# A change to a kernel

A Trainium2 kernel in raw Bass for eight cores. Each change is traced through the code before it is run; then its result is given, and at the end why.

## The inputs

From the reference program:

~~~python
kernel_name = 'mk_seq_preln_d1_jaxref_1024_cff915'
def setup_inputs(seed: int = 0):
    np.random.seed(seed)
    _w = jnp.asarray
    def _L0_attn_setup():
        import jax, jax.numpy as jnp
        import numpy as np
        B_SZ, T, D_MODEL, N_STATE = (4, 4096, 1024, 256)
        D_FF = (int(8 / 3 * D_MODEL) + 7) // 8 * 8
        EPS = 1e-06
        def _rmsnorm(x, w):
            rms = jnp.sqrt(jnp.mean(x * x, axis=-1, keepdims=True) + EPS)
            return x / rms * w
        key = jax.random.key(seed)
        ks = jax.random.split(key, 8)
        return {'x': jax.random.normal(ks[0], (B_SZ, T, D_MODEL), dtype=jnp.float32), 'log_lambda': jax.random.normal(ks[1], (N_STATE,), dtype=jnp.float32) * 0.5 + 3.0, 'B_w': jax.random.normal(ks[2], (N_STATE, D_MODEL), dtype=jnp.float32) / np.sqrt(D_MODEL), 'C_w': jax.random.normal(ks[3], (D_MODEL, N_STATE), dtype=jnp.float32) / np.sqrt(N_STATE), 'D_skip': jnp.zeros((D_MODEL,), dtype=jnp.float32), 'ssm_norm_w': jnp.ones((D_MODEL,), dtype=jnp.float32), 'ffn_norm_w': jnp.ones((D_MODEL,), dtype=jnp.float32), 'w1': jax.random.normal(ks[4], (D_FF, D_MODEL), dtype=jnp.float32) / np.sqrt(D_MODEL), 'w2': jax.random.normal(ks[5], (D_MODEL, D_FF), dtype=jnp.float32) / np.sqrt(D_FF), 'w3': jax.random.normal(ks[6], (D_FF, D_MODEL), dtype=jnp.float32) / np.sqrt(D_MODEL)}
    _L0_attn_in = _L0_attn_setup()
    def _L0_ffn_setup():
        import jax, jax.numpy as jnp
        import numpy as np
        EPS = 1e-05
        def rmsnorm(x):
            return x * jax.lax.rsqrt(jnp.mean(x * x, axis=-1, keepdims=True) + EPS)
        def act_quant(x):
            scale = 127.0 / jnp.clip(jnp.max(jnp.abs(x), axis=-1, keepdims=True), 1e-05)
            q = jnp.clip(jnp.round(x * scale), -128.0, 127.0) / scale
            return x + jax.lax.stop_gradient(q - x)
        def weight_quant(w):
            scale = 1.0 / jnp.clip(jnp.mean(jnp.abs(w)), 1e-05)
            q = jnp.clip(jnp.round(w * scale), -1.0, 1.0) / scale
            return w + jax.lax.stop_gradient(q - w)
        def bitlinear(x, w, b):
            xq = act_quant(rmsnorm(x))
            wq = weight_quant(w)
            return jnp.einsum('bsd,fd->bsf', xq, wq) + b
        key = jax.random.key(seed)
        k0, k1, k2 = jax.random.split(key, 3)
        B, S, D, F = (2, 8192, 1024, 4096)
        x = jax.random.normal(k0, (B, S, D), dtype=jnp.float32)
        w1 = jax.random.normal(k1, (F, D), dtype=jnp.float32) * (1.0 / np.sqrt(D))
        b1 = jnp.zeros((F,), dtype=jnp.float32)
        w2 = jax.random.normal(k2, (D, F), dtype=jnp.float32) * (1.0 / np.sqrt(F))
        b2 = jnp.zeros((D,), dtype=jnp.float32)
        return {'x': x, 'w1': w1, 'b1': b1, 'w2': w2, 'b2': b2}
    _L0_ffn_in = _L0_ffn_setup()
    _d = {
        "L0_attn_x": _L0_attn_in["x"],
        "L0_attn_log_lambda": _L0_attn_in["log_lambda"],
        "L0_attn_B_w": _L0_attn_in["B_w"],
        "L0_attn_C_w": _L0_attn_in["C_w"],
        "L0_attn_D_skip": _L0_attn_in["D_skip"],
        "L0_attn_ssm_norm_w": _L0_attn_in["ssm_norm_w"],
        "L0_attn_ffn_norm_w": _L0_attn_in["ffn_norm_w"],
        "L0_attn_w1": _L0_attn_in["w1"],
        "L0_attn_w2": _L0_attn_in["w2"],
        "L0_attn_w3": _L0_attn_in["w3"],
        "L0_ffn_w1": _L0_ffn_in["w1"],
        "L0_ffn_b1": _L0_ffn_in["b1"],
        "L0_ffn_w2": _L0_ffn_in["w2"],
        "L0_ffn_b2": _L0_ffn_in["b2"],
    }
    _x0 = _d["L0_attn_x"]
    _d["L0_attn_x"] = jax.random.normal(jax.random.fold_in(jax.random.key(seed), 1), (8, 4096, 1024), dtype=_x0.dtype)
    del _x0
    return _d
~~~

## The kernel

This version passes the check below. Parts that the changes do not touch are left out, as marked.

~~~python
import contextlib
import numpy as np
import concourse.bass as bass
import concourse.mybir as mybir
from concourse.bass_utils import run_bass_kernel_spmd
F32 = mybir.dt.float32
BF16 = mybir.dt.bfloat16
FP16 = mybir.dt.float16
FP8 = mybir.dt.float8e4
AF = mybir.ActivationFunctionType
ALU = mybir.AluOpType
AX = mybir.AxisListType
D = 1024
NST = 256
F1 = 2736
F2 = 4096
NC = D // 128
NF = 22
FSL = [(i * 128, min(128, F1 - i * 128)) for i in range(NF)]
GROUPS = [(0, 6), (6, 12), (12, 18), (18, 22)]
EPS_LN = 1e-5
EPS_S = 1e-6
EPS_BL = 1e-5
MAGIC = 12582912.0
HALF = 1536.0
PIECES = [(0, c * 128, j * 512) for c in range(8) for j in range(8)]
PIECES += [(1, c * 128, j * 512) for c in range(32) for j in range(2)]
NPC = len(PIECES)
NTQ = 2
class Waits:
    def __init__(self, e):
        self.e = e
        self.passed = {}
    def wait_ge(self, sem, value):
        if value > self.passed.get(sem.name, 0):
            self.passed[sem.name] = value
            self.e.wait_ge(sem, value)
def build(T=4096):
    TT = 256
    NT = T // TT
    NB = T // 128
    nc = bass.Bass("TRN2", target_bir_lowering=False)
    def dram(name, shape, dt, kind):
        return nc.dram_tensor(name, shape, dt, kind=kind)
# ... lines 45 to 59 left out
    out = dram("out", [T, D], F32, "ExternalOutput").ap()
    xqh = dram("xqh", [T, D], BF16, "Internal").ap()
    xoh = dram("xoh", [T, D], F32, "Internal").ap()
    f1h = dram("f1h", [D, F2], FP8, "Internal").ap()
    f2h = dram("f2h", [F2, D], FP8, "Internal").ap()
    FT = (f1T, f2T)
    FH = (f1h, f2h)
    rearr = lambda ap: ap.rearrange("(c p) t -> p c t", p=128)
    brow = lambda t, n: bass.AP(t, 0, [[0, 128], [1, n]])
    rows = lambda ap, k: ap[k * 128:(k + 1) * 128, :]
    es = contextlib.ExitStack()
    sem = lambda name: es.enter_context(nc.semaphore(name))
    sbA = lambda st, name, shape, dt: st.enter_context(nc.sbuf_tensor(name, shape, dt))
    psA = lambda name, shape: es.enter_context(nc.psum_tensor(name, shape, F32))
    IA = sbA(es, "IA", [128, NB], F32)
    SW = sbA(es, "SW", [128, 2], F32)
    NEGH = sbA(es, "NEGH", [128, 2], F32)
    NEG1 = sbA(es, "NEG1", [128, 1], F32)
    s1 = contextlib.ExitStack()
    w1sb = sbA(s1, "w1sb", [128, NC, F1], BF16)
    w3sb = sbA(s1, "w3sb", [128, NC, F1], BF16)
    ZT = sbA(s1, "ZT", [128, NC, TT], BF16)
    UT = sbA(s1, "UT", [128, NC, TT], BF16)
    bwsb = sbA(s1, "bwsb", [128, NC, NST], BF16)
    cwsb = sbA(s1, "cwsb", [128, 2, D], BF16)
    U = sbA(s1, "U", [128, D], BF16)
    Z = [sbA(s1, "Z%d" % b, [128, D], BF16) for b in range(2)]
    BUS = sbA(s1, "BUS", [128, 2, TT], F32)
    HSB = sbA(s1, "HSB", [128, 2, TT], BF16)
    GS = [sbA(s1, "GS%d" % i, [128, TT], BF16) for i in range(3)]
    GV = sbA(s1, "GV", [128, NF, TT], BF16)
    w2sb = sbA(s1, "w2sb", [128, NF, D], BF16)
    X = sbA(s1, "X", [128, 4, D], F32)
    Tb = [sbA(s1, "T%d" % b, [128, D], F32) for b in range(2)]
    Q = sbA(s1, "Q", [128, D], BF16)
    DP = sbA(s1, "DP", [128, D], F32)
    FNW = sbA(s1, "FNW", [128, D], F32)
    TQ = [sbA(s1, "TQ%d" % i, [128, 512], F32) for i in range(NTQ)]
    TM = sbA(s1, "TM", [128, 512], FP8)
    TO = [sbA(s1, "TO%d" % i, [128, 512], FP8) for i in range(2)]
    SUMS = sbA(s1, "SUMS", [128, NPC], F32)
    SM = sbA(s1, "SM", [128, 112], F32)
    spare = iter(range(0, 112, 2))
    def small(n):
        at = [next(spare) for _ in range((n + 1) // 2)][0]
        return SM[:, at:at + n]
    SUM2 = small(2)
    TH = small(4).rearrange("p (a b) -> p a b", a=2)
    LLS = small(2)
    SNWC = small(NC)
    STATE = small(2)
    STA, STE = [[small(12) for b in range(2)] for _ in range(2)]
    MVA, AR, AA, MVE = [[small(2) for b in range(2)] for _ in range(4)]
    NMA, MS, R3, NME, RE, MXE, GE = [[small(1) for b in range(2)] for _ in range(7)]
    ONES = TQ[0]
    s1.close()
    s2 = contextlib.ExitStack()
    f1q = sbA(s2, "f1q", [128, NC, F2], FP8)
# ... lines 118 to 120 left out
    XQT = [sbA(s2, "XQT%d" % i, [128, NC, 128], BF16) for i in range(3)]
    PRE = [sbA(s2, "PRE%d" % i, [128, 512], F32) for i in range(3)]
    SQJ = sbA(s2, "SQJ", [128, 512], BF16)
    MX8 = sbA(s2, "MX8", [128, 8], F32)
    MS8 = sbA(s2, "MS8", [128, 8], F32)
    SC = [sbA(s2, "SC%d" % i, [128, 1], F32) for i in range(2)]
    MR = sbA(s2, "MR", [128, 2], F32)
    R2 = sbA(s2, "R2", [128, 1], F32)
    G2 = sbA(s2, "G2", [128, 1], F32)
    IV = [sbA(s2, "IV%d" % i, [128, 1], F32) for i in range(2)]
    HQ = sbA(s2, "HQ", [128, F2], BF16)
    H = [sbA(s2, "H%d" % i, [128, F2], FP16) for i in range(2)]
    HQT = [sbA(s2, "HQT%d" % i, [128, F2 // 128, 128], BF16) for i in range(2)]
    XO = [sbA(s2, "XO%d" % i, [128, D], F32) for i in range(3)]
# ... lines 135 to 142 left out
    d_wg = [sem("d_wg%d" % g) for g in range(4)]
    d_w2 = [sem("d_w2%d" % h) for h in range(2)]
    d_x = [sem("d_x%d" % s) for s in range(4)]
    d_ut = sem("d_ut")
    d_zt = sem("d_zt")
    d_xo = [sem("d_xo%d" % s) for s in range(4)]
    d_xq = sem("d_xq")
    d_tq = [sem("d_tq%d" % i) for i in range(NTQ)]
    d_ts = [sem("d_ts%d" % i) for i in range(2)]
    a_set = sem("a_set")
    v_set = sem("v_set")
    g_set = sem("g_set")
    v_as = sem("v_as")
    v_w1, v_w2, v_w3, v_xr, v_z = [sem("v_" + k) for k in ("w1", "w2", "w3", "xr", "z")]
    v_sc = sem("v_sc")
# ... lines 158 to 162 left out
    v_q = sem("v_q")
    v_tm = sem("v_tm")
    v_tn = sem("v_tn")
    v_th = sem("v_th")
    a_u, a_hs, a_si, a_sq, a_v, a_abs = [sem("a_" + k) for k in
                                         ("u", "hs", "si", "sq", "v", "abs")]
    p_bu, p_y, p_val, p_o, p_th = [sem("p_" + k) for k in
                                           ("bu", "y", "val", "o", "th")]
    g_a, g_r3, g_e1, g_e2 = [sem("g_" + k) for k in ("a", "r3", "e1", "e2")]
# ... lines 172 to 181 left out
    a_h, a_hsq = sem("a_h"), sem("a_hsq")
    g_sc, g_c = sem("g_sc"), sem("g_c")
    NG = NF
    slot = lambda t, b: 2 * (t % 2) + b
    P1 = {t: range(32 * (t - 1), 32 * t) for t in range(1, 5)}
    P2 = {t: range(13 * (t - 5), min(13 * (t - 4), NPC)) for t in range(5, 15)}
    def piece(ap, i):
        _, r, c = PIECES[i]
        return ap[r:r + 128, c:c + 512]
    def sync_prog(e):
        q = Waits(e)
        def load_x(t, b):
            s = slot(t, b)
            if t >= 2:
                k = 2 * (t - 2) + b
                q.wait_ge(d_xo[s], 16 * (t // 2))
                q.wait_ge(v_es, 3 * (k + 1))
                q.wait_ge(a_v, k + 1)
            elif t == 1:
                q.wait_ge(a_set, NC)
            e.dma_start(out=X[:, s, :], in_=rows(x, 2 * t + b)).then_inc(d_x[s], 16)
        def store_xo(t, b):
            s = slot(t, b)
            q.wait_ge(v_ev, 2 * t + b + 1)
            e.dma_start(out=rows(xoh, 2 * t + b), in_=X[:, s, :]).then_inc(d_xo[s], 16)
        def store_xq(t, b):
            q.wait_ge(v_q, 2 * t + b + 1)
            e.dma_start(out=rows(xqh, 2 * t + b), in_=Q[:]).then_inc(d_xq, 16)
        def turn_u(t, b):
            q.wait_ge(a_u, 2 * t + b + 1)
            if t:
                q.wait_ge(p_bu, t)
            e.dma_start_transpose(out=UT[:, :, b * 128:(b + 1) * 128], in_=U[:]).then_inc(d_ut, 16)
        def turn_z(t, b):
            q.wait_ge(v_z, 2 * t + b + 1)
            if t:
                q.wait_ge(p_val, NG * t)
            e.dma_start_transpose(out=ZT[:, :, b * 128:(b + 1) * 128],
                                  in_=Z[b][:]).then_inc(d_zt, 16)
        for b in range(2):
            load_x(0, b)
        e.dma_start(out=X[:, 2:4, :], in_=rearr(bwT)).then_inc(d_bw, 16)
        for dst, src in ((SNWC[:], snwc), (LLS[:], ll), (DP[:], brow(dsk, D)),
                         (Tb[0][:], brow(snw, D)), (FNW[:], brow(fnw, D))):
            e.dma_start(out=dst, in_=src).then_inc(d_small, 16)
        for b in range(2):
# ... lines 228 to 230 left out
        for b in range(2):
            turn_z(0, b)
        for t in range(NT):
            for b in range(2):
                if t:
                    store_xo(t - 1, b)
                if t and t + 1 < NT:
                    load_x(t + 1, b)
            for b in range(2):
                if t:
                    store_xq(t - 1, b)
            if t == NT - 1:
                q.wait_ge(p_val, NG * NT)
                q.wait_ge(d_ts[0], 16 * (NPC // 2))
                q.wait_ge(d_ts[1], 16 * (NPC // 2))
                for g in range(8):
                    e.dma_start(out=f1q[:, :, g * 512:(g + 1) * 512],
                                in_=rearr(f1h)[:, :, g * 512:(g + 1) * 512]).then_inc(d_f1[g], 16)
            if t + 1 < NT:
                for b in range(2):
                    turn_u(t + 1, b)
                for b in range(2):
                    turn_z(t + 1, b)
        def turn_xq(i):
            q.wait_ge(d_xq, 16 * (i + 1))
            if i >= 3:
                q.wait_ge(p_m6, 8 * (i - 2))
            e.dma_start_transpose(out=XQT[i % 3][:], in_=rows(xqh, i)).then_inc(d_xqt[i % 3], 16)
        def load_xo(i):
            q.wait_ge(d_xo[i % 4], 16 * (i // 4 + 1))
            if i >= 3:
                q.wait_ge(d_out[i % 3], 16 * (i // 3))
            e.dma_start(out=XO[i % 3][:], in_=rows(xoh, i)).then_inc(d_x2[i % 3], 16)
        def turn_hq(i):
            q.wait_ge(v_hq, i + 1)
            if i >= 2:
                q.wait_ge(p_m7, 2 * (i - 1))
            e.dma_start_transpose(out=HQT[i % 2][:], in_=HQ[:]).then_inc(d_hqt, 16)
        def store_out(i):
            q.wait_ge(v_fin, 2 * (i + 1))
            e.dma_start(out=rows(out, i), in_=XO[i % 3][:]).then_inc(d_out[i % 3], 16)
        for i in range(2):
            turn_xq(i)
        e.dma_start(out=B1T[:], in_=brow(b1d, F2)).then_inc(d_b, 16)
        e.dma_start(out=B2T[:], in_=brow(b2d, D)).then_inc(d_b, 16)
        for b in range(2):
            store_xo(NT - 1, b)
        for g in range(4):
            e.dma_start(out=f2q[:, 8 * g:8 * (g + 1), :],
# ... lines 280 to 285 left out
        for b in range(2):
            store_xq(NT - 1, b)
        turn_hq(0)
        for i in range(NB):
# ... lines 290 to 298 left out
    def pool_prog(e):
        q = Waits(e)
        def group(g):
            f0, f1 = GROUPS[g]
            c0, c1 = f0 * 128, min(f1 * 128, F1)
            for w, wT in ((w1sb, w1T), (w3sb, w3T)):
                e.dma_start(out=w[:, :, c0:c1], in_=rearr(wT)[:, :, c0:c1]).then_inc(d_wg[g], 16)
        def stats_a(t, b):
# ... lines 307 to 319 left out
            q.wait_ge(g_a, 4 * k + 3)
            e.tensor_scalar(out=NMA[b][:], in0=MVA[b][:, 0:1], scalar1=AA[b][:, 0:1],
                            scalar2=-1.0, op0=ALU.mult, op1=ALU.mult).then_inc(g_a, 1)
        def stats_z(t, b):
            k = 2 * t + b
            q.wait_ge(a_sq, k + 1)
            if t:
                q.wait_ge(v_z, k - 1)
                q.wait_ge(g_r3, 2 * (k - 1))
            e.tensor_scalar(out=MS[b][:], in0=MS[b][:], scalar1=1.0, scalar2=EPS_S,
                            op0=ALU.mult, op1=ALU.add).then_inc(g_r3, 1)
            q.wait_ge(g_r3, 2 * k + 1)
            e.tensor_tensor(out=R3[b][:], in0=MS[b][:], in1=NEGH[:, 0:1],
                            op=ALU.pow).then_inc(g_r3, 1)
        def stats_e(t, b):
            k = 2 * t + b
            q.wait_ge(v_es, 3 * (k + 1))
            if t:
                q.wait_ge(a_v, k - 1)
                q.wait_ge(g_e2, 4 * (k - 1))
            e.tensor_scalar(out=NME[b][:], in0=MVE[b][:, 0:1], scalar1=-1.0, scalar2=0.0,
                            op0=ALU.mult, op1=ALU.add).then_inc(g_e1, 1)
            e.tensor_scalar(out=RE[b][:], in0=MVE[b][:, 1:2], scalar1=1.0 + EPS_BL,
                            scalar2=EPS_BL * EPS_LN, op0=ALU.mult, op1=ALU.add).then_inc(g_e1, 1)
            q.wait_ge(g_e1, 3 * k + 2)
            e.tensor_tensor(out=RE[b][:], in0=RE[b][:], in1=NEGH[:, 0:1],
                            op=ALU.pow).then_inc(g_e1, 1)
        def scale_e(t, b):
            k = 2 * t + b
            q.wait_ge(v_mx, k + 1)
            q.wait_ge(g_e1, 3 * (k + 1))
            if t:
                q.wait_ge(v_q1, k - 1)
            e.tensor_scalar(out=MXE[b][:], in0=MXE[b][:], scalar1=RE[b][:], scalar2=1e-5,
                            op0=ALU.mult, op1=ALU.max).then_inc(g_e2, 1)
            q.wait_ge(g_e2, 4 * k + 1)
            e.tensor_scalar(out=IA[:, k:k + 1], in0=MXE[b][:], scalar1=1.0 / 127.0, scalar2=0.0,
                            op0=ALU.mult, op1=ALU.add).then_inc(g_e2, 1)
            q.wait_ge(g_set, 3)
            e.tensor_tensor(out=GE[b][:], in0=MXE[b][:], in1=NEG1[:], op=ALU.pow).then_inc(g_e2, 1)
            q.wait_ge(g_e2, 4 * k + 3)
            e.tensor_scalar(out=GE[b][:], in0=GE[b][:], scalar1=RE[b][:], scalar2=127.0,
                            op0=ALU.mult, op1=ALU.mult).then_inc(g_e2, 1)
        def load_1(i):
            if i >= NTQ:
                q.wait_ge(a_abs, i - NTQ + 1)
            e.dma_start(out=TQ[i % NTQ][:], in_=piece(FT[PIECES[i][0]], i)).then_inc(
                d_tq[i % NTQ], 16)
        def load_2(i):
            if i >= NTQ:
                q.wait_ge(v_tn, i - NTQ + 1)
            else:
                q.wait_ge(p_th, 1)
            n = NPC + i
            e.dma_start(out=TQ[n % NTQ][:], in_=piece(FT[PIECES[i][0]], i)).then_inc(
                d_tq[n % NTQ], 16)
        def store_2(i):
            q.wait_ge(v_tn, i + 1)
            e.dma_start(out=piece(FH[PIECES[i][0]], i), in_=TO[i % 2][:]).then_inc(d_ts[i % 2], 16)
        e.memset(NEGH[:], -0.5).then_inc(g_set, 1)
        e.memset(SUMS[:], 0.0).then_inc(g_set, 1)
        e.memset(NEG1[:], -1.0).then_inc(g_set, 1)
# ... lines 382 to 392 left out
            stats_z(0, b)
        for h in range(2):
            e.dma_start(out=w2sb[:, 11 * h:11 * (h + 1), :],
                        in_=rearr(w2T)[:, 11 * h:11 * (h + 1), :]).then_inc(d_w2[h], 16)
        def pieces(t, n):
            for _ in range(n):
                if t in P1 and nxt[0] < P1[t].stop:
                    load_1(nxt[0])
                    nxt[0] += 1
                elif t in P2 and nxt[1] < P2[t].stop:
                    if nxt[1] >= NTQ:
                        store_2(nxt[1] - NTQ)
                    load_2(nxt[1])
                    nxt[1] += 1
        nxt = [0, 0]
        for t in range(NT):
            last = t + 1 == NT
            for fs in range(NF):
                if t in P1 or fs in (2, 6, 9):
                    pieces(t, 1)
                if t and fs == 0:
                    stats_e(t - 1, 1)
                if t and fs == 1:
                    scale_e(t - 1, 0)
                if t and fs == 5:
                    scale_e(t - 1, 1)
                if not last and fs == 4:
                    stats_a(t + 1, 0)
                if not last and fs == 8:
                    stats_a(t + 1, 1)
                if not last and fs == 19:
                    stats_z(t + 1, 0)
                if not last and fs == 21:
                    stats_z(t + 1, 1)
            pieces(t, 10)
            if t + 1 not in P2 and t in P2:
                for i in range(NPC - NTQ, NPC):
                    store_2(i)
            stats_e(t, 0)
        stats_e(NT - 1, 1)
        for b in range(2):
            scale_e(NT - 1, b)
        def scale_in(i):
            q.wait_ge(g_e2, 4 * (i + 1))
            q.wait_ge(v_th, 5)
            if i >= 2:
                q.wait_ge(v_pre, 8 * (i - 1))
            e.tensor_scalar(out=SC[i % 2][:], in0=IA[:, i:i + 1], scalar1=SW[:, 0:1], scalar2=1.0,
                            op0=ALU.mult, op1=ALU.mult).then_inc(g_sc, 1)
        def chain(i):
            n = 6 * i
            q.wait_ge(v_rd, 2 * (i + 1))
            e.tensor_scalar(out=R2[:], in0=MR[:, 1:2], scalar1=1.0 / F2, scalar2=EPS_BL,
                            op0=ALU.mult, op1=ALU.add).then_inc(g_c, 1)
            q.wait_ge(g_c, n + 1)
            e.tensor_tensor(out=R2[:], in0=R2[:], in1=NEGH[:, 0:1], op=ALU.pow).then_inc(g_c, 1)
            q.wait_ge(g_c, n + 2)
            e.tensor_scalar(out=MR[:, 0:1], in0=MR[:, 0:1], scalar1=R2[:], scalar2=1e-5,
                            op0=ALU.mult, op1=ALU.max).then_inc(g_c, 1)
            q.wait_ge(g_c, n + 3)
            if i:
                q.wait_ge(v_hf, i)
            e.tensor_tensor(out=G2[:], in0=MR[:, 0:1], in1=NEG1[:], op=ALU.pow).then_inc(g_c, 1)
            q.wait_ge(g_c, n + 4)
            e.tensor_scalar(out=G2[:], in0=G2[:], scalar1=R2[:], scalar2=127.0,
                            op0=ALU.mult, op1=ALU.mult).then_inc(g_c, 1)
            if i >= 2:
                q.wait_ge(v_fin, 2 * (i - 1))
            e.tensor_scalar(out=IV[i % 2][:], in0=MR[:, 0:1], scalar1=SW[:, 1:2],
                            scalar2=1.0 / 127.0, op0=ALU.mult, op1=ALU.mult).then_inc(g_c, 1)
        for i in range(2):
            scale_in(i)
        for i in range(NB):
            chain(i)
            if i + 2 < NB:
                scale_in(i + 2)
    def act_prog(e):
        q = Waits(e)
        q.wait_ge(d_small, 80)
        q.wait_ge(d_bw, 16)
        for c in range(NC):
            e.activation(out=bwsb[:, c, :], in_=X[:, 2:4, :].rearrange(
                "p a (c n) -> p (a c) n", c=4)[:, c, :], func=AF.Copy,
                scale=SNWC[:, c:c + 1]).then_inc(a_set, 1)
        e.activation(out=LLS[:], in_=LLS[:], func=AF.Sigmoid).then_inc(a_set, 1)
        def u(t, b):
            k = 2 * t + b
            q.wait_ge(g_a, 4 * (k + 1))
            if k:
                q.wait_ge(d_ut, 16 * k)
            e.activation(out=U[:], in_=X[:, slot(t, b), :], func=AF.Identity, bias=NMA[b][:],
                         scale=AA[b][:, 0:1]).then_inc(a_u, 1)
        def hs(t):
            q.wait_ge(v_sc, 3 * t + 2)
            if t:
                q.wait_ge(p_y, 2 * t)
            e.activation(out=HSB[:], in_=BUS[:], func=AF.Copy).then_inc(a_hs, 1)
        def square(t, b):
            k = 2 * t + b
            q.wait_ge(v_w3, k + 1)
            if t:
                q.wait_ge(d_zt, 32 * t)
                q.wait_ge(g_r3, 2 * (k - 1))
            e.activation(out=Z[b][:], in_=Tb[b][:], func=AF.Square, scale=1.0 / 32.0,
                         accum_out=MS[b][:]).then_inc(a_sq, 1)
        def silu(t, fs):
            n = NF * t + fs
            fsz = FSL[fs][1]
            q.wait_ge(p_val, n + 1)
            if n >= 3:
                q.wait_ge(v_gv, n - 2)
            e.activation(out=GS[n % 3][0:fsz, :], in_=psG[n % 3][0:fsz, 0:TT],
                         func=AF.Silu).then_inc(a_si, 1)
        def centre(t, b):
            k = 2 * t + b
            q.wait_ge(g_e1, 3 * k + 3)
            if t + 1 < NT:
                q.wait_ge(v_z, k + 3)
            e.activation(out=Tb[b][:], in_=X[:, slot(t, b), :], func=AF.Identity,
                         bias=NME[b][:], scale=1.0).then_inc(a_v, 1)
        def abs_pieces(t, n):
            for _ in range(n):
                if t in P1 and nxt[0] < P1[t].stop:
                    i = nxt[0]
                    q.wait_ge(d_tq[i % NTQ], 16 * (i // NTQ + 1))
                    q.wait_ge(g_set, 2)
                    if i:
                        q.wait_ge(a_abs, i)
                    e.activation(out=TQ[i % NTQ][:], in_=TQ[i % NTQ][:], func=AF.Abs,
                                 accum_out=SUMS[:, i:i + 1]).then_inc(a_abs, 1)
                    nxt[0] += 1
        for b in range(2):
            u(0, b)
        hs(0)
        for b in range(2):
            square(0, b)
        nxt = [0]
        for t in range(NT):
            last = t + 1 == NT
            for fs in range(NF):
                silu(t, fs)
                abs_pieces(t, 1)
                if t and fs == 2:
                    centre(t - 1, 1)
                if not last and fs == 8:
                    u(t + 1, 0)
                if not last and fs == 11:
                    u(t + 1, 1)
                if not last and fs == 16:
                    hs(t + 1)
                if not last and fs == 19:
                    square(t + 1, 0)
                if not last and fs == 21:
                    square(t + 1, 1)
            abs_pieces(t, 10)
            centre(t, 0)
        centre(NT - 1, 1)
        for i in range(NB):
            for g in range(8):
                n = 8 * i + g
                q.wait_ge(v_pre, n + 1)
                if i >= 2:
                    q.wait_ge(v_hq, i - 1)
                e.activation(out=H[i % 2][:, g * 512:(g + 1) * 512], in_=PRE[n % 3][:],
                             func=AF.Gelu).then_inc(a_h, 1)
                q.wait_ge(a_h, n + 1)
                if n:
                    q.wait_ge(a_hsq, n)
                if i:
                    q.wait_ge(v_rd, 2 * i)
                e.activation(out=SQJ[:], in_=H[i % 2][:, g * 512:(g + 1) * 512], func=AF.Square,
                             accum_out=MS8[:, g:g + 1]).then_inc(a_hsq, 1)
    def pe_prog(e):
        q = Waits(e)
        def bu(t):
            if t == 0:
                q.wait_ge(a_set, NC)
            else:
                q.wait_ge(v_sc, 3 * t - 1)
            if t == 6:
                q.wait_ge(v_th, 2)
            q.wait_ge(d_ut, 32 * (t + 1))
            for n in range(2):
                for c in range(NC):
                    mm = e.matmul(psBU[:, n * TT:(n + 1) * TT], bwsb[:, c, n * 128:(n + 1) * 128],
                                  UT[:, c, :], start=(c == 0), stop=(c == NC - 1))
            mm.then_inc(p_bu, 1)
        def y(t, b):
            if t == 0:
                q.wait_ge(d_cw, 16)
            q.wait_ge(a_hs, t + 1)
            if t >= 2:
                q.wait_ge(v_ev, 2 * (t - 2) + b + 1)
            for h in range(2):
                for n in range(2):
                    mm = e.matmul(psO[b][:, h * 512:(h + 1) * 512],
                                  HSB[:, n, b * 128:(b + 1) * 128],
                                  cwsb[:, n, h * 512:(h + 1) * 512], start=(n == 0), stop=(n == 1))
            mm.then_inc(p_y, 1)
        def gate_val(t, fs):
            n = NF * t + fs
            off, fsz = FSL[fs]
            if t == 0:
                for g in range(4):
                    if fs == GROUPS[g][0]:
                        q.wait_ge(d_wg[g], 32)
            q.wait_ge(d_zt, 32 * (t + 1))
            if n >= 3:
                q.wait_ge(v_gv, n - 2)
            for k, w in enumerate((w1sb, w3sb)):
                for c in range(NC):
                    mm = e.matmul(psG[n % 3][0:fsz, k * TT:(k + 1) * TT], w[:, c, off:off + fsz],
                                  ZT[:, c, :], start=(c == 0), stop=(c == NC - 1))
            mm.then_inc(p_val, 1)
# ... lines 607 to 625 left out
        for t in range(NT):
# ... lines 627 to 637 left out
            if t == 4:
                q.wait_ge(v_th, 2)
                e.matmul(psBU[:, 0:2], ONES[:, 0:128], SUM2[:], start=True,
                         stop=True).then_inc(p_th, 1)
        def up(i):
            q.wait_ge(d_xqt[i % 3], 16 * (i // 3 + 1))
            for g in range(8):
                n = 8 * i + g
                if i == 0:
                    q.wait_ge(d_f1[g], 16)
                    q.wait_ge(v_gv, NF * NT)
                if n >= 4:
                    q.wait_ge(v_pre, n - 3)
# ... lines 651 to 655 left out
        def dn(i):
            if i < 2:
                q.wait_ge(v_ev, 2 * (NT - 1) + i + 1)
            else:
                q.wait_ge(v_fin, 2 * (i - 1))
# ... lines 661 to 674 left out
    def dve_prog(e):
        q = Waits(e)
        def stats(t, b):
            k = 2 * t + b
            s = slot(t, b)
            q.wait_ge(d_x[s], 16 * (t // 2 + 1))
            if t:
                q.wait_ge(g_a, 4 * (k - 1))
                q.wait_ge(v_w2, k - 1)
                q.wait_ge(v_as, 3 * (k - 1))
            for h in range(2):
                e.bn_stats(out=STA[b][:, 6 * h:6 * h + 6], in_=X[:, s, h * 512:(h + 1) * 512]).then_inc(v_as, 1)
            q.wait_ge(v_as, 3 * k + 2)
            e.bn_aggr(out=MVA[b][:], in_=STA[b]).then_inc(v_as, 1)
        def skip_1(t, b):
            k = 2 * t + b
            q.wait_ge(g_a, 4 * (k + 1))
            q.wait_ge(v_set, 2)
            if t >= 2:
                q.wait_ge(v_q, k - 3)
            if t:
                q.wait_ge(v_z, k - 1)
            e.tensor_scalar(out=Tb[b][:], in0=DP[:], scalar1=AA[b][:, 0:1], scalar2=AA[b][:, 1:2],
                            op0=ALU.mult, op1=ALU.add).then_inc(v_w1, 1)
        def skip_2(t, b):
            k = 2 * t + b
            q.wait_ge(v_w1, k + 1)
            e.scalar_tensor_tensor(out=Tb[b][:], in0=X[:, slot(t, b), :], scalar=MVA[b][:, 0:1],
                                   in1=Tb[b][:], op0=ALU.subtract, op1=ALU.mult).then_inc(v_w2, 1)
        def scan(t):
            for n in range(2):
# ... lines 706 to 718 left out
        def add_y(t, b):
            k = 2 * t + b
            q.wait_ge(p_y, k + 1)
            q.wait_ge(v_w2, k + 1)
            e.tensor_tensor(out=Tb[b][:], in0=Tb[b][:], in1=psO[b][:], op=ALU.add).then_inc(v_w3, 1)
        def skip_x(t, b):
            k = 2 * t + b
            xs = X[:, slot(t, b), :]
            q.wait_ge(v_w3, k + 1)
            e.tensor_tensor(out=xs, in0=xs, in1=Tb[b][:], op=ALU.add).then_inc(v_xr, 1)
        def norm_z(t, b):
            k = 2 * t + b
            q.wait_ge(g_r3, 2 * (k + 1))
            q.wait_ge(d_small, 80)
            e.scalar_tensor_tensor(out=Z[b][:], in0=Tb[b][:], scalar=R3[b][:], in1=FNW[:],
                                   op0=ALU.mult, op1=ALU.mult).then_inc(v_z, 1)
        def gate_val(t, fs):
            n = NF * t + fs
            fsz = FSL[fs][1]
            q.wait_ge(a_si, n + 1)
            q.wait_ge(p_val, n + 1)
            if t:
                q.wait_ge(p_o, 2 * t)
            e.tensor_tensor(out=GV[0:fsz, fs, :], in0=GS[n % 3][0:fsz, :],
                            in1=psG[n % 3][0:fsz, TT:2 * TT], op=ALU.mult).then_inc(v_gv, 1)
        def add_out(t, b):
            k = 2 * t + b
            xs = X[:, slot(t, b), :]
            q.wait_ge(p_o, k + 1)
            q.wait_ge(v_xr, k + 1)
            e.tensor_tensor(out=xs, in0=xs, in1=psO[b][:], op=ALU.add).then_inc(v_ev, 1)
            q.wait_ge(v_ev, k + 1)
            if t:
                q.wait_ge(g_e1, 3 * (k - 1))
                q.wait_ge(v_es, 3 * (k - 1))
            for h in range(2):
                e.bn_stats(out=STE[b][:, 6 * h:6 * h + 6],
                           in_=X[:, slot(t, b), h * 512:(h + 1) * 512]).then_inc(v_es, 1)
            q.wait_ge(v_es, 3 * k + 2)
            e.bn_aggr(out=MVE[b][:], in_=STE[b]).then_inc(v_es, 1)
        def peak(t, b):
            k = 2 * t + b
            q.wait_ge(a_v, k + 1)
            if t:
                q.wait_ge(g_e2, 4 * (k - 1))
            e.tensor_reduce(out=MXE[b][:], in_=Tb[b][:], axis=AX.X, op=ALU.max,
                            apply_absolute_value=True).then_inc(v_mx, 1)
        def quant(t, b):
            k = 2 * t + b
            q.wait_ge(g_e2, 4 * (k + 1))
            e.tensor_scalar(out=Tb[b][:], in0=Tb[b][:], scalar1=GE[b][:], scalar2=MAGIC,
                            op0=ALU.mult, op1=ALU.add).then_inc(v_q1, 1)
            q.wait_ge(v_q1, k + 1)
            if k:
                q.wait_ge(d_xq, 16 * k)
            e.tensor_scalar(out=Q[:], in0=Tb[b][:], scalar1=-MAGIC, scalar2=None,
                            op0=ALU.add).then_inc(v_q, 1)
        def tern(t, n):
            for _ in range(n):
                if t in P2 and nxt[0] < P2[t].stop:
                    i = nxt[0]
                    wi = PIECES[i][0]
                    m = NPC + i
                    w = TQ[m % NTQ]
                    q.wait_ge(v_th, 5)
                    q.wait_ge(d_tq[m % NTQ], 16 * (m // NTQ + 1))
                    if i:
                        q.wait_ge(v_tn, i)
                    e.tensor_scalar(out=TM[:], in0=w[:], scalar1=TH[:, 0, wi:wi + 1], scalar2=None,
                                    op0=ALU.is_gt, saturate=False).then_inc(v_tm, 1)
                    q.wait_ge(v_tm, i + 1)
                    if i >= 2:
                        q.wait_ge(d_ts[i % 2], 16 * (i // 2))
                    e.scalar_tensor_tensor(out=TO[i % 2][:], in0=w[:], scalar=TH[:, 1, wi:wi + 1],
                                           in1=TM[:], op0=ALU.is_lt, op1=ALU.subtract,
                                           reverse1=True, saturate=False).then_inc(v_tn, 1)
                    nxt[0] += 1
        e.memset(STATE[:], 0.0).then_inc(v_set, 1)
        for b in range(2):
            stats(0, b)
        q.wait_ge(d_small, 80)
        e.tensor_tensor(out=DP[:], in0=DP[:], in1=Tb[0][:], op=ALU.mult).then_inc(v_set, 1)
        for b in range(2):
            skip_1(0, b)
# ... lines 803 to 807 left out
        for b in range(2):
            norm_z(0, b)
        nxt = [0]
        for t in range(NT):
            last = t + 1 == NT
            for fs in range(NF):
                gate_val(t, fs)
                if t and fs == 1:
                    peak(t - 1, 0)
                if t and fs == 3:
                    quant(t - 1, 0)
                if t and fs == 5:
                    peak(t - 1, 1)
                if t and fs == 7:
                    quant(t - 1, 1)
                if fs in (2, 6, 9):
                    tern(t, 1)
                if last:
                    continue
                if fs == 4:
                    stats(t + 1, 0)
                if fs == 8:
# ... lines 830 to 838 left out
                if fs == 20:
                    skip_x(t + 1, 0)
            if not last:
                norm_z(t + 1, 0)
                skip_x(t + 1, 1)
                norm_z(t + 1, 1)
            if t == 4:
                q.wait_ge(a_abs, NPC)
                e.tensor_reduce(out=SUM2[:], in_=SUMS[:].rearrange("p (a b) -> p a b", a=2),
                                axis=AX.X, op=ALU.add).then_inc(v_th, 1)
                e.memset(ONES[:, 0:128], 1.0).then_inc(v_th, 1)
            tern(t, 5)
            add_out(t, 0)
            tern(t, 5)
            add_out(t, 1)
            if t == 4:
                q.wait_ge(p_th, 1)
                e.tensor_scalar(out=SW[:], in0=psBU[:, 0:2], scalar1=1.0 / (D * F2), scalar2=1e-5,
                                op0=ALU.mult, op1=ALU.max).then_inc(v_th, 1)
                q.wait_ge(v_th, 3)
                e.tensor_scalar(out=TH[:, 0, :], in0=SW[:], scalar1=0.5, scalar2=None,
                                op0=ALU.mult).then_inc(v_th, 1)
                e.tensor_scalar(out=TH[:, 1, :], in0=SW[:], scalar1=-0.5, scalar2=None,
                                op0=ALU.mult).then_inc(v_th, 1)
        for b in range(2):
            peak(NT - 1, b)
        for b in range(2):
            quant(NT - 1, b)
        def pre(i, g):
            n = 8 * i + g
            q.wait_ge(p_m6, n + 1)
            q.wait_ge(g_sc, i + 1)
            q.wait_ge(d_b, 32)
            if n >= 3:
                q.wait_ge(a_h, n - 2)
            e.scalar_tensor_tensor(out=PRE[n % 3][:], in0=PS6[n % 4][:], scalar=SC[i % 2][:],
                                   in1=B1T[:, g * 512:(g + 1) * 512], op0=ALU.mult,
                                   op1=ALU.add).then_inc(v_pre, 1)
        def hmax(i, g):
            n = 8 * i + g
            q.wait_ge(a_h, n + 1)
            if i:
                q.wait_ge(v_rd, 2 * i)
            e.tensor_reduce(out=MX8[:, g:g + 1], in_=H[i % 2][:, g * 512:(g + 1) * 512], axis=AX.X,
                            op=ALU.max, apply_absolute_value=True).then_inc(v_hm, 1)
        def first(i):
            for g in range(8):
                pre(i, g)
                if g:
                    hmax(i, g - 1)
            hmax(i, 7)
            q.wait_ge(v_hm, 8 * (i + 1))
            q.wait_ge(a_hsq, 8 * (i + 1))
            if i:
                q.wait_ge(g_c, 6 * i)
            e.tensor_reduce(out=MR[:, 0:1], in_=MX8[:], axis=AX.X, op=ALU.max).then_inc(v_rd, 1)
            e.tensor_reduce(out=MR[:, 1:2], in_=MS8[:], axis=AX.X, op=ALU.add).then_inc(v_rd, 1)
        def quant_h(i):
            q.wait_ge(g_c, 6 * i + 5)
            e.tensor_scalar(out=H[i % 2][:], in0=H[i % 2][:], scalar1=G2[:], scalar2=HALF,
                            op0=ALU.mult, op1=ALU.add).then_inc(v_hf, 1)
            q.wait_ge(v_hf, i + 1)
            if i:
                q.wait_ge(d_hqt, 16 * i)
            e.tensor_scalar(out=HQ[:], in0=H[i % 2][:], scalar1=-HALF, scalar2=None,
                            op0=ALU.add).then_inc(v_hq, 1)
        def skip_b(i):
            q.wait_ge(d_x2[i % 3], 16 * (i // 3 + 1))
            e.tensor_tensor(out=XO[i % 3][:], in0=XO[i % 3][:], in1=B2T[:],
                            op=ALU.add).then_inc(v_xb, 1)
        def final(i):
            q.wait_ge(v_xb, i + 1)
            q.wait_ge(g_c, 6 * (i + 1))
            for h in range(2):
                hs = slice(h * 512, (h + 1) * 512)
                q.wait_ge(p_m7, 2 * i + h + 1)
                e.scalar_tensor_tensor(out=XO[i % 3][:, hs], in0=psO[i % 2][:, hs],
                                       scalar=IV[i % 2][:], in1=XO[i % 3][:, hs], op0=ALU.mult,
                                       op1=ALU.add).then_inc(v_fin, 1)
# ... lines 918 to 957 left out
def kernel(**inputs):
    x = np.asarray(inputs["L0_attn_x"], dtype=np.float32)
    B = x.shape[0]
# ... lines 961 to 971 left out
~~~

## The check

Each version is built for the chip and then run in the instruction-level simulator with its race detector on. The run must end, and the outputs must be finite and agree with the reference within bounds. A version can fail by a data race, a semaphore race, a deadlock, NaN or inf, wrong values, a read of memory that it has not written, or a refusal by the build. The simulator fills memory that was never written with NaN and refuses most reads of bytes that still belong to an earlier tile.

## Change 1, to the kernel above

~~~diff
--- before.py
+++ after.py
@@ -26,7 +26,7 @@
 PIECES = [(0, c * 128, j * 512) for c in range(8) for j in range(8)]
 PIECES += [(1, c * 128, j * 512) for c in range(32) for j in range(2)]
 NPC = len(PIECES)
-NTQ = 2
+NTQ = 4
 class Waits:
     def __init__(self, e):
         self.e = e
@@ -82,8 +82,7 @@
     UT = sbA(s1, "UT", [128, NC, TT], BF16)
     bwsb = sbA(s1, "bwsb", [128, NC, NST], BF16)
     cwsb = sbA(s1, "cwsb", [128, 2, D], BF16)
-    U = sbA(s1, "U", [128, D], BF16)
-    Z = [sbA(s1, "Z%d" % b, [128, D], BF16) for b in range(2)]
+    R = [sbA(s1, "R%d" % b, [128, D], BF16) for b in range(2)]
     BUS = sbA(s1, "BUS", [128, 2, TT], F32)
     HSB = sbA(s1, "HSB", [128, 2, TT], BF16)
     GS = [sbA(s1, "GS%d" % i, [128, TT], BF16) for i in range(3)]
@@ -91,7 +90,6 @@
     w2sb = sbA(s1, "w2sb", [128, NF, D], BF16)
     X = sbA(s1, "X", [128, 4, D], F32)
     Tb = [sbA(s1, "T%d" % b, [128, D], F32) for b in range(2)]
-    Q = sbA(s1, "Q", [128, D], BF16)
     DP = sbA(s1, "DP", [128, D], F32)
     FNW = sbA(s1, "FNW", [128, D], F32)
     TQ = [sbA(s1, "TQ%d" % i, [128, 512], F32) for i in range(NTQ)]
@@ -146,8 +144,9 @@
     d_ut = sem("d_ut")
     d_zt = sem("d_zt")
     d_xo = [sem("d_xo%d" % s) for s in range(4)]
-    d_xq = sem("d_xq")
+    d_xq = [sem("d_xq%d" % b) for b in range(2)]
     d_tq = [sem("d_tq%d" % i) for i in range(NTQ)]
+    d_tw = [sem("d_tw%d" % i) for i in range(NTQ)]
     d_ts = [sem("d_ts%d" % i) for i in range(2)]
     a_set = sem("a_set")
     v_set = sem("v_set")
@@ -185,6 +184,8 @@
     slot = lambda t, b: 2 * (t % 2) + b
     P1 = {t: range(32 * (t - 1), 32 * t) for t in range(1, 5)}
     P2 = {t: range(13 * (t - 5), min(13 * (t - 4), NPC)) for t in range(5, 15)}
+    P2_FIRST = min(P2)
+    TERN = (2, 6, 9, 14, 16, 17)
     def piece(ap, i):
         _, r, c = PIECES[i]
         return ap[r:r + 128, c:c + 512]
@@ -206,18 +207,18 @@
             e.dma_start(out=rows(xoh, 2 * t + b), in_=X[:, s, :]).then_inc(d_xo[s], 16)
         def store_xq(t, b):
             q.wait_ge(v_q, 2 * t + b + 1)
-            e.dma_start(out=rows(xqh, 2 * t + b), in_=Q[:]).then_inc(d_xq, 16)
+            e.dma_start(out=rows(xqh, 2 * t + b), in_=R[b][:]).then_inc(d_xq[b], 16)
         def turn_u(t, b):
             q.wait_ge(a_u, 2 * t + b + 1)
             if t:
                 q.wait_ge(p_bu, t)
-            e.dma_start_transpose(out=UT[:, :, b * 128:(b + 1) * 128], in_=U[:]).then_inc(d_ut, 16)
+            e.dma_start_transpose(out=UT[:, :, b * 128:(b + 1) * 128], in_=R[b][:]).then_inc(d_ut, 16)
         def turn_z(t, b):
             q.wait_ge(v_z, 2 * t + b + 1)
             if t:
                 q.wait_ge(p_val, NG * t)
             e.dma_start_transpose(out=ZT[:, :, b * 128:(b + 1) * 128],
-                                  in_=Z[b][:]).then_inc(d_zt, 16)
+                                  in_=R[b][:]).then_inc(d_zt, 16)
         for b in range(2):
             load_x(0, b)
         e.dma_start(out=X[:, 2:4, :], in_=rearr(bwT)).then_inc(d_bw, 16)
@@ -252,7 +253,7 @@
                 for b in range(2):
                     turn_z(t + 1, b)
         def turn_xq(i):
-            q.wait_ge(d_xq, 16 * (i + 1))
+            q.wait_ge(d_xq[i % 2], 16 * (i // 2 + 1))
             if i >= 3:
                 q.wait_ge(p_m6, 8 * (i - 2))
             e.dma_start_transpose(out=XQT[i % 3][:], in_=rows(xqh, i)).then_inc(d_xqt[i % 3], 16)
@@ -360,19 +361,11 @@
             q.wait_ge(g_e2, 4 * k + 3)
             e.tensor_scalar(out=GE[b][:], in0=GE[b][:], scalar1=RE[b][:], scalar2=127.0,
                             op0=ALU.mult, op1=ALU.mult).then_inc(g_e2, 1)
-        def load_1(i):
-            if i >= NTQ:
-                q.wait_ge(a_abs, i - NTQ + 1)
+        def load_2(i):
+            if i < NTQ:
+                q.wait_ge(p_th, 1)
             e.dma_start(out=TQ[i % NTQ][:], in_=piece(FT[PIECES[i][0]], i)).then_inc(
-                d_tq[i % NTQ], 16)
-        def load_2(i):
-            if i >= NTQ:
-                q.wait_ge(v_tn, i - NTQ + 1)
-            else:
-                q.wait_ge(p_th, 1)
-            n = NPC + i
-            e.dma_start(out=TQ[n % NTQ][:], in_=piece(FT[PIECES[i][0]], i)).then_inc(
-                d_tq[n % NTQ], 16)
+                d_tw[i % NTQ], 16)
         def store_2(i):
             q.wait_ge(v_tn, i + 1)
             e.dma_start(out=piece(FH[PIECES[i][0]], i), in_=TO[i % 2][:]).then_inc(d_ts[i % 2], 16)
@@ -396,20 +389,16 @@
                         in_=rearr(w2T)[:, 11 * h:11 * (h + 1), :]).then_inc(d_w2[h], 16)
         def pieces(t, n):
             for _ in range(n):
-                if t in P1 and nxt[0] < P1[t].stop:
-                    load_1(nxt[0])
+                if t in P2 and nxt[0] < P2[t].stop:
+                    i = nxt[0]
+                    store_2(i)
+                    if i + NTQ < NPC:
+                        load_2(i + NTQ)
                     nxt[0] += 1
-                elif t in P2 and nxt[1] < P2[t].stop:
-                    if nxt[1] >= NTQ:
-                        store_2(nxt[1] - NTQ)
-                    load_2(nxt[1])
-                    nxt[1] += 1
-        nxt = [0, 0]
+        nxt = [0]
         for t in range(NT):
             last = t + 1 == NT
             for fs in range(NF):
-                if t in P1 or fs in (2, 6, 9):
-                    pieces(t, 1)
                 if t and fs == 0:
                     stats_e(t - 1, 1)
                 if t and fs == 1:
@@ -424,14 +413,17 @@
                     stats_z(t + 1, 0)
                 if not last and fs == 21:
                     stats_z(t + 1, 1)
-            pieces(t, 10)
-            if t + 1 not in P2 and t in P2:
-                for i in range(NPC - NTQ, NPC):
-                    store_2(i)
+                if fs in TERN:
+                    pieces(t, 1)
+            pieces(t, 3)
             stats_e(t, 0)
+            pieces(t, 4)
+            if t + 1 == P2_FIRST:
+                for i in range(NTQ):
+                    load_2(i)
+        scale_e(NT - 1, 0)
         stats_e(NT - 1, 1)
-        for b in range(2):
-            scale_e(NT - 1, b)
+        scale_e(NT - 1, 1)
         def scale_in(i):
             q.wait_ge(g_e2, 4 * (i + 1))
             q.wait_ge(v_th, 5)
@@ -478,9 +470,11 @@
         def u(t, b):
             k = 2 * t + b
             q.wait_ge(g_a, 4 * (k + 1))
-            if k:
-                q.wait_ge(d_ut, 16 * k)
-            e.activation(out=U[:], in_=X[:, slot(t, b), :], func=AF.Identity, bias=NMA[b][:],
+            if t == 1:
+                q.wait_ge(d_zt, 32)
+            elif t > 1:
+                q.wait_ge(d_xq[b], 16 * (t - 1))
+            e.activation(out=R[b][:], in_=X[:, slot(t, b), :], func=AF.Identity, bias=NMA[b][:],
                          scale=AA[b][:, 0:1]).then_inc(a_u, 1)
         def hs(t):
             q.wait_ge(v_sc, 3 * t + 2)
@@ -490,10 +484,10 @@
         def square(t, b):
             k = 2 * t + b
             q.wait_ge(v_w3, k + 1)
-            if t:
-                q.wait_ge(d_zt, 32 * t)
+            q.wait_ge(d_ut, 32 * (t + 1))
+            if t:
                 q.wait_ge(g_r3, 2 * (k - 1))
-            e.activation(out=Z[b][:], in_=Tb[b][:], func=AF.Square, scale=1.0 / 32.0,
+            e.activation(out=R[b][:], in_=Tb[b][:], func=AF.Square, scale=1.0 / 32.0,
                          accum_out=MS[b][:]).then_inc(a_sq, 1)
         def silu(t, fs):
             n = NF * t + fs
@@ -510,16 +504,20 @@
                 q.wait_ge(v_z, k + 3)
             e.activation(out=Tb[b][:], in_=X[:, slot(t, b), :], func=AF.Identity,
                          bias=NME[b][:], scale=1.0).then_inc(a_v, 1)
+        def load_abs(i):
+            e.dma_start(out=TQ[i % NTQ][:], in_=piece(FT[PIECES[i][0]], i)).then_inc(
+                d_tq[i % NTQ], 16)
         def abs_pieces(t, n):
             for _ in range(n):
                 if t in P1 and nxt[0] < P1[t].stop:
                     i = nxt[0]
                     q.wait_ge(d_tq[i % NTQ], 16 * (i // NTQ + 1))
                     q.wait_ge(g_set, 2)
-                    if i:
-                        q.wait_ge(a_abs, i)
                     e.activation(out=TQ[i % NTQ][:], in_=TQ[i % NTQ][:], func=AF.Abs,
                                  accum_out=SUMS[:, i:i + 1]).then_inc(a_abs, 1)
+                    if i and i - 1 + NTQ < NPC:
+                        q.wait_ge(a_abs, i)
+                        load_abs(i - 1 + NTQ)
                     nxt[0] += 1
         for b in range(2):
             u(0, b)
@@ -531,7 +529,8 @@
             last = t + 1 == NT
             for fs in range(NF):
                 silu(t, fs)
-                abs_pieces(t, 1)
+                if fs not in (2, 8, 11, 16, 19, 21):
+                    abs_pieces(t, 1)
                 if t and fs == 2:
                     centre(t - 1, 1)
                 if not last and fs == 8:
@@ -544,7 +543,10 @@
                     square(t + 1, 0)
                 if not last and fs == 21:
                     square(t + 1, 1)
-            abs_pieces(t, 10)
+            if t == 0:
+                for i in range(NTQ):
+                    load_abs(i)
+            abs_pieces(t, 16)
             centre(t, 0)
         centre(NT - 1, 1)
         for i in range(NB):
@@ -730,7 +732,7 @@
             k = 2 * t + b
             q.wait_ge(g_r3, 2 * (k + 1))
             q.wait_ge(d_small, 80)
-            e.scalar_tensor_tensor(out=Z[b][:], in0=Tb[b][:], scalar=R3[b][:], in1=FNW[:],
+            e.scalar_tensor_tensor(out=R[b][:], in0=Tb[b][:], scalar=R3[b][:], in1=FNW[:],
                                    op0=ALU.mult, op1=ALU.mult).then_inc(v_z, 1)
         def gate_val(t, fs):
             n = NF * t + fs
@@ -769,19 +771,17 @@
             e.tensor_scalar(out=Tb[b][:], in0=Tb[b][:], scalar1=GE[b][:], scalar2=MAGIC,
                             op0=ALU.mult, op1=ALU.add).then_inc(v_q1, 1)
             q.wait_ge(v_q1, k + 1)
-            if k:
-                q.wait_ge(d_xq, 16 * k)
-            e.tensor_scalar(out=Q[:], in0=Tb[b][:], scalar1=-MAGIC, scalar2=None,
+            q.wait_ge(d_zt, 32 * min(t + 2, NT))
+            e.tensor_scalar(out=R[b][:], in0=Tb[b][:], scalar1=-MAGIC, scalar2=None,
                             op0=ALU.add).then_inc(v_q, 1)
         def tern(t, n):
             for _ in range(n):
                 if t in P2 and nxt[0] < P2[t].stop:
                     i = nxt[0]
                     wi = PIECES[i][0]
-                    m = NPC + i
-                    w = TQ[m % NTQ]
+                    w = TQ[i % NTQ]
                     q.wait_ge(v_th, 5)
-                    q.wait_ge(d_tq[m % NTQ], 16 * (m // NTQ + 1))
+                    q.wait_ge(d_tw[i % NTQ], 16 * (i // NTQ + 1))
                     if i:
                         q.wait_ge(v_tn, i)
                     e.tensor_scalar(out=TM[:], in0=w[:], scalar1=TH[:, 0, wi:wi + 1], scalar2=None,
@@ -820,7 +820,7 @@
                     peak(t - 1, 1)
                 if t and fs == 7:
                     quant(t - 1, 1)
-                if fs in (2, 6, 9):
+                if fs in TERN:
                     tern(t, 1)
                 if last:
                     continue
@@ -847,9 +847,12 @@
                 e.tensor_reduce(out=SUM2[:], in_=SUMS[:].rearrange("p (a b) -> p a b", a=2),
                                 axis=AX.X, op=ALU.add).then_inc(v_th, 1)
                 e.memset(ONES[:, 0:128], 1.0).then_inc(v_th, 1)
-            tern(t, 5)
+            tern(t, 3)
             add_out(t, 0)
-            tern(t, 5)
+            if last:
+                peak(t, 0)
+                quant(t, 0)
+            tern(t, 4)
             add_out(t, 1)
             if t == 4:
                 q.wait_ge(p_th, 1)
@@ -860,10 +863,6 @@
                                 op0=ALU.mult).then_inc(v_th, 1)
                 e.tensor_scalar(out=TH[:, 1, :], in0=SW[:], scalar1=-0.5, scalar2=None,
                                 op0=ALU.mult).then_inc(v_th, 1)
-        for b in range(2):
-            peak(NT - 1, b)
-        for b in range(2):
-            quant(NT - 1, b)
         def pre(i, g):
             n = 8 * i + g
             q.wait_ge(p_m6, n + 1)
@@ -884,6 +883,10 @@
         def first(i):
             for g in range(8):
                 pre(i, g)
+                if i == 0 and g == 2:
+                    peak(NT - 1, 1)
+                if i == 0 and g == 4:
+                    quant(NT - 1, 1)
                 if g:
                     hmax(i, g - 1)
             hmax(i, 7)
~~~

### Trace

1. The diff, in order.
 - NTQ goes from 2 to 4, so TQ has four 2 KiB slots.
 - U, Z and Q are replaced by R[0] and R[1].
 - d_xq becomes a pair, and d_tw (four) is new. P2_FIRST = 5 and TERN are new.
 - Sync: store_xq, turn_u and turn_z read R[b]; turn_xq waits on d_xq[i % 2].
 - Pool: load_1 is gone, load_2 uses d_tw, pieces is rewritten, and the tail becomes scale_e(NT-1,0), stats_e(NT-1,1), scale_e(NT-1,1).
 - ACT: u and square write R[b] with new waits; ACT now loads the abs pieces.
 - DVE: norm_z and quant write R[b]; tern is re-placed; peak and quant of the last tile move, b=0 before add_out(15,1) and b=1 into `first(0)`.

2. Space. U+Z+Q was 2048+4096+2048 = 8192 bytes and R is 4096. TQ grows by 4096, so the s1 total is unchanged.

3. Abs pieces. At t=0 ACT loads pieces 0..3. Per t in 1..4, 16 of the 22 fs slots plus 16 at the end give 32 pieces, matching P1. Piece i=1 waits a_abs ≥ 1, then loads piece 4 into slot 0, whose reader was piece 0. Piece i=124 loads 127; i=125 fails `i - 1 + NTQ < NPC`. Piece 127 waits d_tq[3] ≥ 16·32 = 512, and slot 3 receives 32 loads. The dropped wait on the previous abs concerns separate SUMS columns and TQ slots. DVE still waits `a_abs, NPC`.

4. Ternary pieces. load_2(0..3) run at the end of t=4 after p_th ≥ 1, so the PE read of ONES = TQ[0] has finished, and p_th follows all abs reads through v_th. Each trip waits v_tn ≥ i+1 in store_2(i), then loads i+4 into the slot just freed. Per t, Pool and DVE each do 6+3+4 = 13; 9·13 = 117, and t=14 does the remaining 11. Can Pool block DVE here? DVE's tern(i) needs load i, issued four pieces earlier, and TO's d_ts wait needs store i-2, two pieces earlier on Pool. At the tile end, tern(t,3) precedes add_out(t,0) on DVE, and pieces(t,3) precedes stats_e(t,0) on Pool. No cycle in this part.

5. R[b] in steady state, order u, turn_u, square, norm_z, turn_z, quant, store_xq.
 - u(1,b) waits d_zt ≥ 32, so both turn_z(0) reads are done.
 - square(t,b) waits d_ut ≥ 32(t+1): both turn_u reads are done.
 - norm_z follows square through g_r3.
 - quant(t,b) waits d_zt ≥ 32·min(t+2,16). For t=0 that is 64, so tile 1's turn_z reads are done.
 - u(t,b), t>1, waits d_xq[b] ≥ 16(t-1): stores of tiles 0..t-2 are done. u(2,0) in loop 1 needs store_xq(0,0), issued after quant(0,0) at fs 3; u(2,0) runs at fs 8.

6. R[b] at the end, with NT=16. The last u is u(15,b), in loop 14; it waits d_xq[b] ≥ 224, which covers stores 0..13. In loop 15, fs 3, quant(14,0) writes R[0] and raises v_q to 29. Sync then issues store_xq(14,0), reading R[0]. No u(16,0) exists. The next writer of R[0] is quant(15,0), between add_out(15,0) and add_out(15,1).

7. Does anything order quant(15,0) after that store's read? The removed lines were `if k: q.wait_ge(d_xq, 16 * k)`. The replacement waits d_zt ≥ 32·min(17,16) = 512, the value quant(14,0) already waited for, so Waits emits nothing. Its other waits are g_e2 ≥ 124 and v_q1; peak adds a_v. Those trace back through scale_e, stats_e, centre and add_out to PE and DVE work. The tile-15 turn_z that raised d_zt was issued before store_xq(14,0). A printed wait for d_xq[0] ≥ 240 occurs only in turn_xq(28), far later on sync; a left-out line that used the old scalar d_xq would also have appeared in the diff. The Trainium skill's DMA page says data has landed only on the full semaphore count, and DVE consults no such count here. The DMA read of R[0] and the DVE write are therefore unordered. quant(14,1)'s store and quant(15,1) have the same gap on R[1].

8. The moved peak(15,1). Pool's tail is scale_e(15,1), then `scale_in(i)`. scale_e(15,1) waits v_mx ≥ 32, raised by peak(15,1). That now sits in first(0) at g == 2, after pre(0,0), which waits g_sc ≥ 1. g_sc is raised only by scale_in(0), behind scale_e(15,1) on Pool's strict FIFO. This closes a cycle: DVE at pre(0,0) and Pool at scale_e(15,1) stop for ever.

9. Aliasing. R lies 103936 to 108032 bytes into s1. If the hidden s2 lines hold fp8 f2q plus the biases, HQ or H covers part of R while the last store is outstanding. Those sizes are partly unseen, and step 8 stops execution before any H or HQ write, so this adds nothing.

10. Weighing. Both faults hold on every schedule. The missing order on R[0] is met inside tile 15, before add_out(15,1); the cycle is met only at the first pre of phase two. The removed d_xq wait leaves the pair unordered whatever the timing, so the race detector should report the data race first. The hang would be the outcome if that pair escaped it. A pass is not expected.

Verdict before the run: it fails with a data race (chance of passing: 3 in 100).

### Result

The version failed with a data race.

~~~text
RaceCondition: Single-core race (core 0)
WRITE(R0) without proper synchronization with prior op READ(R0) that updates d_xq0 to 240, but this WRITE only waited on d_xq0 >= 224. The prior op is SDMA packets on HWDGE queue of SP (qSPDynamicHW) engines 0,1,2,3,4,5,6,7,8,9,10,11,12,13,14,15 (#160 on engine 0).
Prior Instruction I-22511 :  SP DMACopy out=[dt.bfloat16@xqh_set+3670016:[[1024, 128], [1, 1024]]] in=[dt.bfloat16@R0_set:[[1024, 128], [1, 1024]]] queue=qSPDynamicHW mode=Copy oob_is_err=True cce_op=AluOpType.bypass single_packet=False ant_dge_precooked=True  update:S[d_xq0]+=16
Current Instruction I-15405 : DVE TensorScalarPtr out=[dt.bfloat16@R0_set:[[1024, 128], [1, 1024]]] in=[dt.float32@T0_set:[[1024, 128], [1, 1024]], -12582912] op0=AluOpType.add reverse0=False op1=AluOpType.bypass reverse1=False apply_transpose=False is_tensor_scalar_addr=False is_scalar_tensor_tensor=False is_tensor_tensor_scan=False negate_second_output=False  update:S[v_q]++1
~~~

## Trying a fix

Step 7 found this: I-15405 is quant(15,0) writing R0, I-22511 is store_xq(14,0), which brings d_xq0 to 240; 224 is all that u(15,0) waited for. The wait belongs in quant for both buffers. The patch also mends step 8's cycle and step 9's likely overlap.

~~~diff
--- before.py
+++ after.py
@@ -83,5 +83,4 @@
     bwsb = sbA(s1, "bwsb", [128, NC, NST], BF16)
     cwsb = sbA(s1, "cwsb", [128, 2, D], BF16)
-    R = [sbA(s1, "R%d" % b, [128, D], BF16) for b in range(2)]
     BUS = sbA(s1, "BUS", [128, 2, TT], F32)
     HSB = sbA(s1, "HSB", [128, 2, TT], BF16)
@@ -91,4 +90,5 @@
     X = sbA(s1, "X", [128, 4, D], F32)
     Tb = [sbA(s1, "T%d" % b, [128, D], F32) for b in range(2)]
+    R = [sbA(s1, "R%d" % b, [128, D], BF16) for b in range(2)]
     DP = sbA(s1, "DP", [128, D], F32)
     FNW = sbA(s1, "FNW", [128, D], F32)
@@ -424,5 +424,4 @@
         scale_e(NT - 1, 0)
         stats_e(NT - 1, 1)
-        scale_e(NT - 1, 1)
         def scale_in(i):
             q.wait_ge(g_e2, 4 * (i + 1))
@@ -455,4 +454,5 @@
         for i in range(2):
             scale_in(i)
+        scale_e(NT - 1, 1)
         for i in range(NB):
             chain(i)
@@ -773,4 +773,6 @@
             q.wait_ge(v_q1, k + 1)
             q.wait_ge(d_zt, 32 * min(t + 2, NT))
+            if t:
+                q.wait_ge(d_xq[b], 16 * t)
             e.tensor_scalar(out=R[b][:], in0=Tb[b][:], scalar1=-MAGIC, scalar2=None,
                             op0=ALU.add).then_inc(v_q, 1)
~~~

quant(15,b) now waits for d_xq[b] at 240, raised by a store that sync issues before its p_val wait. Pool runs scale_in(0) and scale_in(1) before scale_e(15,1), so pre(0,0) can pass and peak(15,1) follows. R moves behind Tb, likely above every phase-two tensor, with the s1 total unchanged. BUS through Tb shift down by 4096 bytes; their last uses precede the v_ev and v_pre waits. Unseen sizes and lines remain the main risk. Chance of passing: 83 in 100.

The patched version passed the check.

The pass confirms the wait in `quant` together with the Pool move; no run tested the Pool hunk or the move of R alone, and the patched version was not run on a chip. The wait cures the race and adds no order before tile 15, where `u` already asked as much. The interleaved peak and quant stay; nothing of the change is given up. "Likely above every phase-two tensor" rests on left-out sizes. The try's "their last uses precede the v_ev and v_pre waits" is false for two of the moved tensors: `quant(15, 1)` still reads and writes `Tb[1]` after `pre(0, 0)` to `pre(0, 4)` have raised v_pre, and `store_xo(15, b)` reads X only after its v_ev wait. What keeps them whole is that they likely lie above the phase-two tensors too, which rests on the same left-out sizes.

## Why change 1 failed

The rule is the Trainium skill's DMA page: data has landed only at the full semaphore count. Before the change `if k: q.wait_ge(d_xq, 16 * k)` gave Q that wait on every tile; the wait on d_zt that replaced it is not on a store's count. Up to tile 14 the wait in the next tile's `u` made up for it; for tile 15 there is no next `u`. So a chip could be harmed too: a late store would send tile 15's values to tile 14's xqh rows (not run).

The trace in hindsight. The forecast of a data race was right. Steps 6 and 7 decided it.

Step 8 says "g_sc is raised only by scale_in(0)"; every `scale_in(i)` raises it, but all follow `scale_e(NT - 1, 1)` on Pool, so its cycle stands in the code. The run stopped at the race, so that hang is not run. The patched version lacks it: `scale_e(NT - 1, 1)` now follows the first two `scale_in` calls.

Step 7's "the same gap on R[1]" goes too far. No semaphore wait on that store covers `quant(15, 1)`, but it stands behind `pre(0, 0)`, which waits for p_m6, and `up(0)` first waits for the full count of d_f1[0]. That load follows `store_xq(14, 1)` on the same queue, and by the Trainium skill's DMA page both are spread over all 16 engines; within one ring a later packet's write comes after an earlier packet's read, so the store has read R[1] by then. The line that raises p_m6 is left out, so this is inferred. Change 1 could not reach `quant(15, 1)` in any case, because it lies behind step 8's cycle. The added wait takes `d_xq[b]` and covers both buffers.

Step 9 rested on left-out lines. Its "adds nothing" holds only while step 8's cycle stands: once that is opened, H or HQ could be written before the last use of R. The patched version also moves R behind Tb, and no run shown tests that move alone.

To carry over. When several buffers are merged and a buffer's reuse wait is handed to the next stage's writer, check the last trip, where that next writer does not exist and a `min(...)` makes the remaining wait repeat an old value. When an instruction moves behind a phase's first step, check what the other engine's queue holds before the signal that step needs.
